# A change to a kernel

A Trainium2 kernel in raw Bass. Each change is traced through the code before it is run; then its result is given, and at the end why.

## The inputs

From the reference program:

~~~python
kernel_name = 'mk_gnn_preln_d4_gnn_r32_75fcd3'
~~~

The reference program's inputs, by name, type and shape:

~~~text
x: float32 [3125, 128]
src: int32 [100000]
dst: int32 [100000]
edge_type_16: int32 [100000]
edge_weight: float32 [100000]
L0_gnn_beta: float32 [1]
L0_gnn_eps: float32 [1]
L1_gnn_W1: float32 [128, 128]
L1_gnn_att_src1: float32 [4, 32]
L1_gnn_att_dst1: float32 [4, 32]
L1_gnn_b1: float32 [128]
L1_gnn_W2: float32 [128, 128]
L1_gnn_att_src2: float32 [4, 32]
L1_gnn_att_dst2: float32 [4, 32]
L1_gnn_b2: float32 [128]
L2_gnn_W: float32 [3, 128, 128]
L2_gnn_b: float32 [3, 128]
L2_gnn_gamma: float32 [3, 128]
L2_gnn_beta: float32 [3, 128]
L3_gnn_rel_weights: float32 [16, 128, 128]
L3_gnn_w_lin: float32 [128, 128]
L3_gnn_b_lin: float32 [128]
~~~

## The kernel

This version passes the check below. Parts that the changes do not touch are left out, as marked.

~~~python
from contextlib import ExitStack, contextmanager
import concourse.bass as bass
from concourse import mybir
FP32 = mybir.dt.float32
I32 = mybir.dt.int32
BF16 = mybir.dt.bfloat16
ALU = mybir.AluOpType
ACT = mybir.ActivationFunctionType
AX = mybir.AxisListType
P = 128
N_NODES, D = 3125, 128
N_EDGES = 100000
NT = -(-N_NODES // P)
NPAD = NT * P
LAST_ROWS = N_NODES - (NT - 1) * P
NC_ = -(-N_EDGES // P)
FULL_CHUNKS = N_EDGES // P
TAIL = N_EDGES - FULL_CHUNKS * P
CB = -(-NC_ // P)
NPAIRS = NC_ + NT - 1
G = 4
R = 4
U = R * G
B = 8
BITS = 12
BIT = 2.0 ** 50
ITERS = -(-NPAIRS // U)
NPP = CB * P
NPAIRS_PAD = ITERS * U
HEADS, HC = 4, 32
GROW = D + HEADS
GROW3 = GROW + 3 * HEADS
L0_ROW = D + 2
N_RELS = 16
EPS = 1e-5
# ... lines 36 to 41 stand in the diff
    def __call__(self, ins):
        self.n += 1
        ins.then_inc(self.sem, 1)
        self.eng.wait_ge(self.sem, self.base + self.n)
@contextmanager
def phase(nc):
    sems = []
    with ExitStack() as ctx:
        def give_back():
            for s in sems:
                nc.sync.sem_clear(s)
                nc.release_semaphore(s)
        ctx.callback(give_back)
        def sb(name, shape, dt=FP32):
            return ctx.enter_context(nc.sbuf_tensor(f"{name}_{nc.next_id()}", shape, dt))
        def ps(name, shape, dt=FP32):
            return ctx.enter_context(nc.psum_tensor(f"{name}_{nc.next_id()}", shape, dt))
        def sem(name, for_pool_dma=False):
            s = nc.alloc_semaphore(f"{name}_{nc.next_id()}")
            if not for_pool_dma:
                sems.append(s)
            return s
        yield sb, ps, sem, (lambda: ctx.enter_context(nc.Block()))
def bc(ap, n):
    return ap.unsqueeze(len(ap.shape)).to_broadcast([*ap.shape, n])
def mid(ap, n):
    return ap.unsqueeze(1).to_broadcast([ap.shape[0], n, ap.shape[1]])
def at(i, n=1):
    return bass.ds(i, n)
FETCH_BLOCK = 256
def loop(eng, n):
    eng.addr_align(FETCH_BLOCK)
    return eng.Fori(0, n)
def setup(nc, a, m):
    with phase(nc) as (sb, ps, sem, block_):
        raw = [sb(f"raw{k}", [P, CB, P], I32) for k in range(3)]
        w_raw = sb("w_raw", [P, CB, P])
        rec = sb("rec", [P, CB, 4, P])
# ... lines 80 to 88 left out
        below = sb("below", [P, NC_ - 1])
# ... lines 90 to 96 left out
        tile_all_i, tile_all = sb("tile_all_i", [P, NPP], I32), sb("tile_all", [P, NPP])
        tile_first = sb("tile_first", [1, NPP])
        last_pair, last_pair_i = sb("last_pair", [P, 1]), sb("last_pair_i", [P, 1], I32)
        hi_i = sb("hi_i", [P, NPP], I32)
        psum = ps("tp", [P, 2, 4, P])
        made, loaded, ends_in, cleared = sem("made"), sem("loaded"), sem("ends_in"), sem("cleared")
        keyed, spread, coded = sem("keyed"), sem("spread"), sem("coded")
        chunks_known, recs_in, pairs_in = sem("chunks_known"), sem("recs_in", True), sem("pairs_in")
        rec_ready, tile_ready, tile_out, row_in = sem("rec_ready"), sem("tile_ready"), sem("tile_out"), sem("row_in")
        word = sb("word", [1, 1 + NPP // G])
        ends_known, rows_spread = sem("ends_known"), sem("rows_spread")
        stored, local, turned, taken, d_, b_in = sem("stored"), sem("local"), sem("turned"), sem("taken"), sem("d"), sem("b_in")
        block = block_()
# ... lines 110 to 160 left out
        def _(dve):
# ... lines 162 to 211 left out
            for b in range(CB):
                last = v.tensor_scalar(rec_pair[:, b, P:2 * P], rec_pair[:, b, P:2 * P], tile_128[:, b:b + 1], None, ALU.subtract)
                step(last)
            v.nop().then_inc(local, 1)
            for b in range(CB):
                dve.wait_ge(turned, 2 * b + 1)
                q = psum[:, 0, :, :]
                cols = slice(b * P, b * P + P)
# ... lines 220 to 223 left out
                v.tensor_scalar(m.ev_pair[:, cols], q[:, 2, :], m.beta[:, 0:1], None, ALU.mult).then_inc(taken, 1)
                dve.wait_ge(turned, 2 * b + 2)
                step(v.tensor_copy(m.src_col[:, cols], psum[:, 1, 0, :]))
                v.tensor_copy(m.ev_col[:, cols], psum[:, 1, 1, :]).then_inc(taken, 1)
# ... lines 228 to 232 left out
        def _(pe):
            pe.wait_ge(local, 1)
            pe.wait_ge(rec_ready, 1)
            for b in range(CB):
                if b:
                    pe.wait_ge(taken, 2 * b - 1)
                for k in range(4):
                    last = nc.tensor.transpose(psum[:, 0, k, :], rec_pair[:, b, k * P:(k + 1) * P], m.ident[:, :])
                last.then_inc(turned, 1)
                if b:
                    pe.wait_ge(taken, 2 * b)
                nc.tensor.transpose(psum[:, 1, 0, :], rec[:, b, 0, :], m.ident[:, :])
                nc.tensor.transpose(psum[:, 1, 1, :], ev[:, b, :], m.ident[:, :]).then_inc(turned, 1)
def source_softmax(nc, m):
    blocks = -(-NC_ // B)
# ... lines 248 to 250 left out
    with phase(nc) as (sb, ps, sem, block_):
# ... lines 252 to 254 left out
        unit = sb("unit", [P, 1])
        onehot = sb("onehot", [P, 2, B, P])
        same = sb("same", [P, 2, B, P], BF16)
        mx, below, ex, mates, per_mate, share = (sb(n, [P, 2, B]) for n in ("mx", "below", "ex", "mates", "per_mate", "share"))
        hi1 = sb("hi1", [P, 2, B, NT])
        moved = sb("moved", [P, 2, B, 3 * NT])
        chunk_max = sb("chunk_max", [P, B, NT])
        block_max, new_max, block_sum = sb("block_max", [P, NT]), sb("new_max", [P, NT]), sb("block_sum", [P, NT])
        gap, shrink = sb("gap", [P, B + 1, NT]), sb("shrink", [P, B + 1, NT])
        scaled = sb("scaled", [P, B, NT])
        alike = ps("alike", [P, 2, B, P])
        psum = ps("node", [P, 2, B, P])
# ... lines 267 to 274 stand in the diff
                for tile in (left[b], right[b]):
                    sp.dma_start(tile[1:, :], m.bits_dram[:, at(blk * (B * P), B * P)]).then_inc(bits_in[b], 16)
                sp.dma_start(values[b][:, :], m.values_dram[:, at(blk * (B * P), B * P)]).then_inc(bits_in[b], 16)
            load(0, 0)
            load(1, 1)
            sp.wait_ge(laid, 1)
            load(2, 0)
            with loop(sp, blocks // 2) as i:
                for b in range(2):
                    blk = i * 2 + b
                    sp.wait_ge(laid, blk + 2)
                    sp.nop(nofuse=True)
                    load(blk + 3, 1 - b)
        @block.vector
        def _(dve):
# ... lines 290 to 296 left out
            v.memset(m.seg_max[:, :], -BIG).then_inc(d_, 1)
            def place(n, b):
                v.tensor_tensor(onehot[:, b, :, :], mid(m.iota[:, :], B), bc(m.lo_col[:, at(n * B, B)], P), ALU.is_equal)
            def begin(n, b):
                cols = at(n * B, B)
                v.tensor_tensor(hi1[:, b, :, :], mid(m.iota[:, 0:NT], B), bc(m.hi_col[:, cols], NT), ALU.is_equal)
                dve.wait_ge(laid, n + 1)
                v.tensor_reduce(mx[:, b, :], alike[:, b, :, :], AX.X, ALU.max).then_inc(peaked, 1)
                dve.wait_ge(peaked, n + 1)
                v.tensor_tensor(below[:, b, :], m.ev_col[:, cols], mx[:, b, :], ALU.subtract).then_inc(gap1, 1)
            def complete(n, b):
# ... lines 308 to 311 left out
                v.tensor_tensor(share[:, b, :], mx[:, b, :], per_mate[:, b, :], ALU.mult).then_inc(shared, 1)
                v.tensor_tensor(moved[:, b, :, 0:NT], hi1[:, b, :, :], bc(ex[:, b, :], NT), ALU.mult)
                dve.wait_ge(shared, n * 2 + 2)
                v.tensor_tensor(moved[:, b, :, NT:W2], hi1[:, b, :, :], bc(share[:, b, :], NT), ALU.mult).then_inc(ready, 1)
# ... lines 316 to 320 left out
            with loop(dve, blocks // 2) as i:
                for b in range(2):
# ... lines 323 to 333 left out
                    v.tensor_tensor(gap[:, B, :], m.seg_max[:, :], new_max[:, :], ALU.subtract).then_inc(gap2, 1)
# ... lines 335 to 343 left out
        def _(act):
            def weigh(n, b):
# ... lines 346 to 349 left out
                nc.scalar.activation(ex[:, b, :], below[:, b, :], ACT.Exp).then_inc(exp1, 1)
# ... lines 351 to 361 left out
        def _(pe):
            def lay(b, loads):
                pe.wait_ge(bits_in[b], loads)
                for half in range(2):
                    cols = slice(half * 512, (half + 1) * 512)
                    out = alike[:, b, half * 4:half * 4 + 4, :].rearrange("p u e -> p (u e)")
                    nc.tensor.matmul(out, ones3[:, :], values[b][:, cols], start=True, stop=False, skip_group_check=True)
                    for u in range(half * 4, half * 4 + 4):
                        c = slice(u * P, (u + 1) * P)
                        last = nc.tensor.matmul(alike[:, b, u, :], left[b][:, c], right[b][:, c], start=False, stop=True, skip_group_check=True)
                last.then_inc(laid, 1)
            def move(n, b):
                pe.wait_ge(ready, n + 1)
                for u in range(B):
                    last = nc.tensor.matmul(psum[:, b, u, 0:3 * NT], onehot[:, b, u, :], moved[:, b, u, :], start=True, stop=True)
                last.then_inc(summed, 1)
# ... lines 378 to 381 left out
            lay(0, 96)
            move(0, 0)
            with loop(pe, blocks // 2) as i:
                for b in range(2):
                    blk = i * 2 + b
# ... lines 387 to 392 stand in the diff
        sq = sb("sq", [P, NT, D])
        d_, var_ready, root = sem("d"), sem("var_ready"), sem("root")
        block = block_()
        @block.vector
        def _(dve):
            v = nc.vector
            step = Chain(dve, d_)
            step(v.tensor_reduce(total[:, :], m.x[:, :, :], AX.X, ALU.add))
            step(v.tensor_scalar(total[:, :], total[:, :], 1.0 / D, None, ALU.mult))
            step(v.tensor_tensor(out[:, :, 0:D], m.x[:, :, :], bc(total[:, :], D), ALU.subtract))
            step(v.tensor_tensor(sq[:, :, :], out[:, :, 0:D], out[:, :, 0:D], ALU.mult))
            step(v.tensor_reduce(var[:, :], sq[:, :, :], AX.X, ALU.add))
            v.tensor_scalar(var[:, :], var[:, :], 1.0 / D, EPS, ALU.mult, ALU.add).then_inc(var_ready, 1)
            dve.wait_ge(root, 1)
# ... lines 407 to 410 left out
        def _(act):
            act.wait_ge(var_ready, 1)
            nc.scalar.activation(var[:, :], var[:, :], ACT.Sqrt).then_inc(root, 1)
def l0_table(nc, m):
    with phase(nc) as (sb, ps, sem, block_):
        sq, rows = sb("sq", [P, NT, D]), sb("rows", [P, NT, L0_ROW])
        norm, den = sb("norm", [P, NT]), sb("den", [P, NT])
        d_, n2, root, ready, out = sem("d"), sem("n2"), sem("root"), sem("ready"), sem("out")
        block = block_()
        @block.vector
        def _(dve):
# ... lines 422 to 427 left out
            dve.wait_ge(root, 1)
# ... lines 429 to 432 left out
            v.tensor_tensor(rows[:, :, 0:D], m.h[:, :, :], bc(den[:, :], D), ALU.mult).then_inc(ready, 1)
        @block.scalar
        def _(act):
            act.wait_ge(n2, 1)
            nc.scalar.activation(norm[:, :], norm[:, :], ACT.Sqrt).then_inc(root, 1)
        @block.sync
        def _(sp):
            sp.wait_ge(ready, 1)
            sp.dma_start(m.l0_dram.rearrange("(t p) w -> p t w", p=P), rows[:, :, :]).then_inc(out, 16)
            sp.wait_ge(out, 16)
# ... lines 443 to 447 left out
    for gi in range(ITERS * R):
# ... lines 449 to 454 left out
def edge_sum(nc, m, table, index=None, weight=None, mode="plain"):
    with phase(nc) as (sb, ps, sem, block_):
# ... lines 457 to 466 left out
        total = ps("total", [P, 8 * 512])
# ... lines 468 to 471 left out
        cleared, placed, termed, weighed, hot, summed, scaled_up, closed, d_ = (sem(n) for n in (
            "cleared", "placed", "termed", "weighed", "hot", "summed", "scaled_up", "closed", "d"))
        block = block_()
        if gathers:
            @block.gpsimd
            def _(pool):
                fetch_groups(nc, pool, index, table, ring, fetched, summed if mode == "plain" else scaled_up)
        else:
            @block.sync
            def _(sp):
                with loop(sp, ITERS) as i:
                    for g in range(R):
                        sp.wait_ge(scaled_up, i * R + g + 1)
                        sp.nop(nofuse=True)
                        sp.dma_start(ring[:, g * G:(g + 1) * G, :],
                                     table[at((i * R + g) * (G * P), G * P), :].rearrange("(u p) w -> p u w", p=P)).then_inc(fetched[g], 16)
# ... lines 488 to 599 left out
        row_no, hit, which = sb("row_no", [P, G, HEADS]), sb("hit", [P, G, HEADS]), sb("which", [P, G, HEADS])
# ... lines 601 to 605 left out
        upto = sb("upto", [P, HEADS, NPAIRS_PAD])
        spread = ps("spread", [P, 2, 2, HEADS * P])
# ... lines 608 to 610 left out
        ring_free, placed, hot, spr, red, noted, flip, turned, made, counted, d_ = (
            sem(n) for n in ("ring_free", "placed", "hot", "spr", "red", "noted", "flip", "turned", "made", "counted", "d"))
        block = block_()
        @block.gpsimd
        def _(pool):
            nc.gpsimd.iota(row_no[:, :, :], [[-NTERM, G], [-1, HEADS]], 0, 1, allow_small_or_imprecise_dtypes=True).then_inc(counted, 1)
            fetch_groups(nc, pool, m.src_pair, m.gat_dram, ring, fetched, ring_free)
# ... lines 618 to 722 left out
def gat_expand(nc, m):
    with phase(nc) as (sb, ps, sem, block_):
        W = 2 * HEADS
# ... lines 726 to 732 left out
        placed, hot, flip, turn, expd, noted, made, d_ = (sem(n) for n in ("placed", "hot", "flip", "turn", "expd", "noted", "made", "d"))
        block = block_()
# ... lines 735 to 796 left out
        psum = ps("flip", [P, 2, 4, P])
        flipped, taken = sem("flipped"), sem("taken")
        block = block_()
        groups = [range(t, min(t + 4, NT)) for t in range(0, NT, 4)]
        @block.tensor
        def _(pe):
            for g, tiles in enumerate(groups):
                if g >= 2:
                    pe.wait_ge(taken, g - 1)
                for k, t in enumerate(tiles):
                    last = nc.tensor.transpose(psum[:, g % 2, k, :], src[:, t, 0:D], m.ident[:, :])
                last.then_inc(flipped, 1)
        @block.scalar
        def _(act):
            for g, tiles in enumerate(groups):
                act.wait_ge(flipped, g + 1)
                n = len(tiles)
                nc.scalar.activation(dst[:, tiles[0] * P:(tiles[0] + n) * P].rearrange("p (k e) -> p k e", k=n),
                                     psum[:, g % 2, 0:n, :], ACT.Copy).then_inc(taken, 1)
def project(nc, m, weight, out, scale=None):
    with phase(nc) as (sb, ps, sem, block_):
        w = sb("w", [P, D])
        psum = ps("proj", [P, 4, 512])
        w_in, done, taken = sem("w_in"), sem("done"), sem("taken")
        block = block_()
        @block.sync
        def _(sp):
            sp.dma_start(w[:, :], weight).then_inc(w_in, 16)
        @block.tensor
        def _(pe):
            pe.wait_ge(w_in, 16)
            for t in range(NT):
                if t >= 4:
                    pe.wait_ge(taken, t - 3)
                nc.tensor.matmul(psum[:, t % 4, 0:D], m.hT[:, t * P:(t + 1) * P], w[:, :], start=True, stop=True).then_inc(done, 1)
        @block.scalar
        def _(act):
            for t in range(NT):
                act.wait_ge(done, t + 1)
                kw = {} if scale is None else {"scale": scale[:, t:t + 1]}
                nc.scalar.activation(out[:, t, 0:D], psum[:, t % 4, 0:D], ACT.Copy, **kw).then_inc(taken, 1)
def store_table(nc, table, rows):
    with phase(nc) as (sb, ps, sem, block_):
        out = sem("out")
        block = block_()
        @block.sync
        def _(sp):
            sp.dma_start(table.rearrange("(t p) w -> p t w", p=P), rows).then_inc(out, 16)
            sp.wait_ge(out, 16)
# ... lines 846 to 850 left out
        d_, ready, root = sem("d"), sem("ready"), sem("root")
        block = block_()
# ... lines 853 to 869 left out
        def _(act):
            act.wait_ge(ready, 1)
            nc.scalar.activation(safe[:, :], safe[:, :], ACT.Sqrt).then_inc(root, 1)
def gat_layer(nc, m, weight, att_src, att_dst, bias):
    flip_nodes(nc, m, m.h, m.hT)
    rows = m.acc2
    with phase(nc) as (sb0, ps0, sem0, block0):
        hw = sb0("hw", [P, NT, D])
        project(nc, m, weight, hw)
        with phase(nc) as (sb, ps, sem, block_):
            att = [sb(f"att{k}", [P, D]) for k in range(2)]
            prod = sb("prod", [P, NT, D])
            parts = sb("parts", [P, NT, 3, HEADS], BF16)
            rest, back = sb("rest", [P, NT, HEADS]), sb("back", [P, NT, HEADS])
            att_in, d_ = sem("att_in"), sem("d")
            block = block_()
            @block.sync
            def _(sp):
                for k, v in enumerate((att_src, att_dst)):
                    sp.dma_start(att[k][:, :], row_of(v.rearrange("h c -> (h c)"))).then_inc(att_in, 16)
# ... lines 890 to 904 left out
    with phase(nc) as (sb, ps, sem, block_):
        tmp, own = sb("tmp", [P, NT, HEADS]), sb("own", [P, NT, HEADS])
        d_, ready, exped = sem("d"), sem("ready"), sem("exped")
        block = block_()
# ... lines 909 to 919 left out
        def _(act):
            act.wait_ge(ready, 1)
            nc.scalar.activation(m.own[:, :, :], own[:, :, :], ACT.Exp).then_inc(exped, 1)
    gat_expand(nc, m)
    with nc.sbuf_tensor(f"ex_parts_{nc.next_id()}", [P, NPAIRS_PAD, 3 * HEADS], BF16) as m.ex_parts:
        with phase(nc) as (sb, ps, sem, block_):
            d_, ready, exped = sem("d"), sem("ready"), sem("exped")
# ... lines 927 to 932 left out
            def _(dve):
# ... lines 934 to 938 left out
                v.tensor_scalar(exp_, exp_, 0.0, None, ALU.min).then_inc(ready, 1)
# ... lines 940 to 947 left out
            def _(act):
                act.wait_ge(ready, 1)
                nc.scalar.activation(exp_, exp_, ACT.Exp).then_inc(exped, 1)
        edge_sum(nc, m, m.rows_dram, mode="heads")
    with phase(nc) as (sb, ps, sem, block_):
        b_row, neg = sb("b_row", [P, D]), sb("neg", [P, NT, D])
        b_in, d_, ready, exped = sem("b_in"), sem("d"), sem("ready"), sem("exped")
        block = block_()
        @block.sync
        def _(sp):
            sp.dma_start(b_row[:, :], row_of(bias)).then_inc(b_in, 16)
        @block.vector
        def _(dve):
# ... lines 961 to 965 left out
            for h in range(HEADS):
                cols = slice(h * HC, (h + 1) * HC)
# ... lines 968 to 971 left out
            step(v.tensor_tensor(m.h[:, :, :], m.h[:, :, :], mid(b_row[:, :], NT), ALU.add))
            v.tensor_scalar(neg[:, :, :], m.h[:, :, :], 0.0, None, ALU.min).then_inc(ready, 1)
# ... lines 974 to 977 left out
        def _(act):
            act.wait_ge(ready, 1)
            nc.scalar.activation(neg[:, :, :], neg[:, :, :], ACT.Exp).then_inc(exped, 1)
def add_to_x(nc, m, src):
    with phase(nc) as (sb, ps, sem, block_):
        block = block_()
# ... lines 984 to 1017 stand in the diff
                step(v.scalar_tensor_tensor(m.lastT[:, :], m.hT[:, :], par[:, 0:1], m.lastT[:, :], ALU.add, ALU.add))
            for k, (s, e) in enumerate(pieces):
                step(v.bn_stats(stats[:, k, :], m.lastT[:, s:e]))
            step(v.bn_aggr(mv[:, :], stats[:, :, :].rearrange("p k s -> p (k s)")))
            v.tensor_scalar(scale[:, :], mv[:, 1:2], EPS, None, ALU.add).then_inc(var_ready, 1)
            dve.wait_ge(root, 1)
            step(v.reciprocal(scale[:, :], scale[:, :]))
# ... lines 1025 to 1034 stand in the diff
        rows = sb("rows", [P, 2, N_RELS, D])
        psum = ps("rel", [P, 2, 4, 512])
        w_in, done, taken = sem("w_in"), sem("done"), sem("taken")
        out = [sem("out0"), sem("out1")]
        block = block_()
        table = m.rel_dram.rearrange("(r t p) f -> t p r f", r=N_RELS, p=P)
        @block.sync
        def _(sp):
            sp.dma_start(w[:, :, :], rel_weights.rearrange("r i h -> i r h")).then_inc(w_in, 16)
            for t in range(NT):
                sp.wait_ge(taken, 4 * (t + 1))
                sp.dma_start(table[t], rows[:, t % 2, :, :]).then_inc(out[t % 2], 16)
            for k in range(2):
                sp.wait_ge(out[k], 16 * ((NT + 1 - k) // 2))
        @block.tensor
        def _(pe):
            pe.wait_ge(w_in, 16)
            for t in range(NT):
                for g in range(4):
                    if t >= 2:
                        pe.wait_ge(taken, 4 * (t - 2) + g + 1)
                    nc.tensor.matmul(psum[:, t % 2, g, :], m.hT[:, t * P:(t + 1) * P],
                                     w[:, 4 * g:4 * g + 4, :].rearrange("p r f -> p (r f)"), start=True, stop=True).then_inc(done, 1)
        @block.scalar
        def _(act):
            for t in range(NT):
                if t >= 2:
                    act.wait_ge(out[t % 2], 16 * (t // 2))
                for g in range(4):
                    act.wait_ge(done, 4 * t + g + 1)
                    nc.scalar.activation(rows[:, t % 2, 4 * g:4 * g + 4, :].rearrange("p r f -> p (r f)"),
                                         psum[:, t % 2, g, :], ACT.Copy).then_inc(taken, 1)
def rgcn_finish(nc, m, b_lin, out_dram):
    with phase(nc) as (sb, ps, sem, block_):
        b_row = sb("b_row", [P, D])
        b_in, d_, ready, tanhed, final, out = (sem(n) for n in ("b_in", "d", "ready", "tanhed", "final", "out"))
        block = block_()
        @block.sync
        def _(sp):
            sp.dma_start(b_row[:, :], row_of(b_lin)).then_inc(b_in, 16)
            sp.wait_ge(final, 1)
            sp.dma_start(out_dram[0:(NT - 1) * P, :].rearrange("(t p) f -> p t f", p=P), m.x[:, 0:NT - 1, :]).then_inc(out, 16)
            sp.dma_start(out_dram[(NT - 1) * P:, :], m.x[0:LAST_ROWS, NT - 1, :]).then_inc(out, 16)
            sp.wait_ge(out, 32)
        @block.vector
        def _(dve):
# ... lines 1081 to 1085 left out
            v.tensor_tensor(m.acc[:, :, 0:D], m.acc[:, :, 0:D], mid(b_row[:, :], NT), ALU.add).then_inc(ready, 1)
            dve.wait_ge(tanhed, 1)
            v.tensor_tensor(m.x[:, :, :], m.x[:, :, :], m.acc[:, :, 0:D], ALU.add).then_inc(final, 1)
        @block.scalar
        def _(act):
            act.wait_ge(ready, 1)
            nc.scalar.activation(m.acc[:, :, 0:D], m.acc[:, :, 0:D], ACT.Tanh).then_inc(tanhed, 1)
class Memory:
    pass
def gnn_kernel(nc, a, out_dram, stop=99):
    m = Memory()
    with ExitStack() as ctx:
        def sb(name, shape, dt=FP32):
            return ctx.enter_context(nc.sbuf_tensor(name, shape, dt))
        m.iota, m.ident = sb("iota", [P, P]), sb("ident", [P, P])
        m.pcol = sb("pcol", [P, 1])
        m.beta, m.eps1 = sb("beta", [P, 1]), sb("eps1", [P, 1])
        m.x, m.h = sb("x", [P, NT, D]), sb("h", [P, NT, D])
        m.acc, m.acc2 = sb("acc", [P, NT, GROW]), sb("acc2", [P, NT, GROW3])
        m.dinv, m.cnt_inv = sb("dinv", [P, NT]), sb("cnt_inv", [P, NT])
        m.src_pair, m.rel_pair = sb("src_pair", [P, NPP], I32), sb("rel_pair", [P, NPP], I32)
        m.loc_pair, m.w1 = sb("loc_pair", [P, NPP]), sb("w1", [P, NPP, 2])
        m.tile_row = sb("tile_row", [1, NPP], I32)
        m.fresh = sb("fresh", [P, NPP])
        m.end_row = sb("end_row", [1, P], I32)
        m.word_row = sb("word_row", [1, 1 + NPP // G], I32)
        def dram(name, shape, dt=FP32):
            return nc.dram_tensor(name, shape, dt, kind="Internal").ap()
        m.rec_dram = dram("rec_dram", [NPP, 4 * P])
# ... lines 1115 to 1121 stand in the diff
                return early.enter_context(nc.sbuf_tensor(name, shape, FP32))
            m.src_col, m.ev_col, m.hi_col, m.lo_col = (sb0(n, [P, NPP]) for n in ("src_col", "ev_col", "hi_col", "lo_col"))
# ... lines 1124 to 1134 stand in the diff
                def sb1(name, shape):
                    return middle.enter_context(nc.sbuf_tensor(name, shape, FP32))
                m.a_src, m.a_dst, m.top, m.own = (sb1(n, [P, NT, HEADS]) for n in ("a_src", "a_dst", "top", "own"))
                m.am = sb1("am", [P, NT, 2 * HEADS])
                m.as_pair, m.ex_pair = sb1("as_pair", [P, NPP * HEADS]), sb1("ex_pair", [P, NPP * HEADS])
                m.am_pair = sb1("am_pair", [P, (G + NPAIRS_PAD) * 2 * HEADS])
                layernorm_relu(nc, m, m.h)
                gat_layer(nc, m, a["L1_gnn_W1"], a["L1_gnn_att_src1"], a["L1_gnn_att_dst1"], a["L1_gnn_b1"])
                gat_layer(nc, m, a["L1_gnn_W2"], a["L1_gnn_att_src2"], a["L1_gnn_att_dst2"], a["L1_gnn_b2"])
                add_to_x(nc, m, m.h[:, :, :])
# ... lines 1145 to 1150 stand in the diff
                    gcn_layer(nc, m, l, a["L2_gnn_W"][l], a["L2_gnn_b"][l], a["L2_gnn_gamma"][l], a["L2_gnn_beta"][l])
                flip_nodes(nc, m, m.hT[:, :].rearrange("p (t n) -> p t n", t=NT), m.h[:, :, :].rearrange("p t f -> p (t f)"))
                add_to_x(nc, m, m.h[:, :, :])
        layernorm_relu(nc, m, m.h)
        flip_nodes(nc, m, m.h, m.hT)
        rgcn_table(nc, m, a["L3_gnn_rel_weights"])
        project(nc, m, a["L3_gnn_w_lin"], m.acc2)
        edge_sum(nc, m, m.rel_dram, index=m.rel_pair)
# ... lines 1159 to 1177 left out
~~~

## The check

Each version is built for the chip and then run in the instruction-level simulator with its race detector on. The run must end, and the outputs must be finite and agree with the reference within bounds. A version can fail by a data race, a semaphore race, a deadlock, NaN or inf, wrong values, a read of memory that it has not written, or a refusal by the build. The simulator fills memory that was never written with NaN and refuses most reads of bytes that still belong to an earlier tile.

## Change 1, to the kernel above

~~~diff
--- before.py
+++ after.py
@@ -36,6 +36,12 @@
 BIG = 2.0 ** 100
 PAD_NODE = NPAD - 1
 FAR = 1 << 20
+NCELLS = NT * NT
+NCH = -(-(NC_ + NCELLS) // P) * P
+BB = 8
+RING = 2 * BB
+SELECT = 20
+NOWHERE = 1 << 20
 class Chain:
     def __init__(self, eng, sem, base=0):
         self.eng, self.sem, self.n, self.base = eng, sem, 0, base
@@ -267,8 +273,12 @@
         bits_in = [sem("bits_in0"), sem("bits_in1")]
         made, laid, peaked, gap1, exp1, shared, ready, summed, gap2, exp2, d_ = (sem(n) for n in (
             "made", "laid", "peaked", "gap1", "exp1", "shared", "ready", "summed", "gap2", "exp2", "d"))
+        moved_on = [sem(f"moved_on{g}", True) for g in range(R)]
         block = block_()
         K = 9
+        @block.gpsimd
+        def _(pool):
+            sort_edges(nc, m, pool, moved_on)
         @block.sync
         def _(sp):
             def load(blk, b):
@@ -387,6 +397,287 @@
                     pe.wait_ge(exp1, blk + 2)
                     lay(1 - b, (i + b) * 48 + 96)
                     move(blk + 1, 1 - b)
+def cells(nc, m):
+    KB = NCH // P
+    with phase(nc) as (sb, ps, sem, block_):
+        tile_all_i, tile_all = sb("tile_all_i", [P, NPP], I32), sb("tile_all", [P, NPP])
+        tile_col_i, tile_col = sb("tile_col_i", [P, CB], I32), sb("tile_col", [P, CB])
+        later, later_b = sb("later", [P, P]), sb("later_b", [P, P], BF16)
+        ones, ones_b = sb("ones", [P, P]), sb("ones_b", [P, 1], BF16)
+        of_tile = sb("of_tile", [P, CB, NT], BF16)
+        tile_of = sb("tile_of", [P, NPP])
+        before = sb("before", [P, CB * (CB + 1) // 2, P], BF16)
+        hi_i, hi, inside, lo = sb("hi_i", [P, NPP], I32), sb("hi", [P, NPP]), sb("inside", [P, NPP]), sb("lo", [P, NPP])
+        strip = sb("strip", [P, NPP, NT], BF16)
+        counts = sb("counts", [P, CB, NT], BF16)
+        size, size_i, chunks, upto, base, base128 = (sb("size", [NT, NT]), sb("size_i", [NT, NT], I32), sb("chunks", [NT, NT]),
+                                                     sb("upto", [NT, NT]), sb("base", [NT, NT]), sb("base128", [NT, NT]))
+        spread_base = sb("spread_base", [NT, NT, NT])
+        first = sb("first", [P, CB, NT])
+        row = [r.rearrange("p t f -> p (t f)")[0:1, 0:P * NT] for r in (m.acc[:, :, :], m.acc2[:, :, :])]
+        prod = sb("prod", [P, 2, SELECT * NT])
+        slot, slot_i, chunk_of = tile_all, hi_i, lo
+        kcol = sb("kcol", [P, KB])
+        cell = sb("cell", [P, KB])
+        scratch = m.h[:, :, :].rearrange("p t f -> p (t f)")
+        cell_all, spare, below = scratch[:, 0:NCH], scratch[0:1, NCH:2 * NCH], scratch[:, 0:NCELLS]
+        empty = m.keep[:, 0:NCH * 3 // 4]
+        psum = ps("rank", [P, 8, 512])
+        tiles_in, numbered, split, totalled, counted, sized, summed, based, spread, offs, taken, ranked, select, d_ = (
+            sem(n) for n in ("tiles_in", "numbered", "split", "totalled", "counted", "sized", "summed", "based", "spread", "offs",
+                             "taken", "ranked", "select", "d"))
+        first_ready, first_out, cell_ready, cell_out, cells_in, blank, blanked = (
+            sem(n) for n in ("first_ready", "first_out", "cell_ready", "cell_out", "cells_in", "blank", "blanked"))
+        row_in = [sem("row_in0"), sem("row_in1")]
+        block = block_()
+        groups = [range(j, min(j + SELECT, P * b + P)) for b in range(CB) for j in range(P * b, P * b + P, SELECT)]
+        per_block = -(-P // SELECT)
+        @block.gpsimd
+        def _(pool):
+            nc.gpsimd.iota(spare.rearrange("p (k r) -> p k r", r=RING), [[0, NCH // RING], [1, RING]], NCELLS, 0,
+                           allow_small_or_imprecise_dtypes=True).then_inc(numbered, 1)
+            nc.gpsimd.iota(kcol[:, :], [[P, KB]], 0, 1, allow_small_or_imprecise_dtypes=True).then_inc(numbered, 1)
+            nc.gpsimd.memset(empty, 1000.0).then_inc(blank, 1)
+        @block.sync
+        def _(sp):
+            with nc.allow_non_contiguous_dma(reason="one number a pair"):
+                sp.dma_start(tile_col_i[:, :], m.tile_dram.rearrange("(b p) -> p b", p=P)).then_inc(tiles_in, 16)
+            sp.dma_start(tile_all_i[:, :], m.tile_dram.rearrange("(o j) -> o j", o=1).to_broadcast([P, NPP])).then_inc(tiles_in, 16)
+            sp.wait_ge(blank, 1)
+            for k in range(4):
+                sp.dma_start(m.cells_dram.rearrange("(q p k) c -> q p (k c)", q=4, p=P)[k], empty).then_inc(blanked, 16)
+            sp.wait_ge(first_ready, 1)
+            sp.dma_start(m.first_dram.rearrange("(b p) t -> p b t", p=P), first[:, :, :]).then_inc(first_out, 16)
+            sp.wait_ge(first_out, 16)
+            for b in range(CB):
+                if b >= 2:
+                    sp.wait_ge(ranked, per_block * (b - 1))
+                sp.dma_start(row[b % 2], m.first_dram[b * P:(b + 1) * P, :].rearrange("(o p) t -> o (p t)", o=1)).then_inc(row_in[b % 2], 16)
+            sp.wait_ge(cell_ready, 1)
+            with nc.allow_non_contiguous_dma(reason="one number a chunk"):
+                sp.dma_start(m.cell_dram.rearrange("(b p) -> p b", p=P), cell[:, :]).then_inc(cell_out, 16)
+            sp.wait_ge(cell_out, 16)
+            sp.dma_start(cell_all, m.cell_dram.rearrange("(o k) -> o k", o=1).to_broadcast([P, NCH])).then_inc(cells_in, 16)
+            sp.wait_ge(blanked, 64)
+        @block.vector
+        def _(dve):
+            v = nc.vector
+            step = Chain(dve, d_)
+            step(v.memset(ones[:, :], 1.0))
+            step(v.memset(ones_b[:, :], 1.0))
+            step(v.tensor_scalar(later[:, :], m.iota[:, :], m.pcol[:, 0:1], None, ALU.is_gt))
+            step(v.tensor_copy(later_b[:, :], later[:, :]))
+            step(v.tensor_scalar(hi_i[:, :], m.src_pair[:, :], 7, None, ALU.arith_shift_right))
+            step(v.tensor_copy(hi[:, :], hi_i[:, :]))
+            step(v.tensor_copy(lo[:, :], m.src_pair[:, :]))
+            step(v.scalar_tensor_tensor(m.rec[:, :, 0], hi[:, 0:NPAIRS_PAD], float(P), lo[:, 0:NPAIRS_PAD], ALU.mult, ALU.subtract))
+            step(v.tensor_copy(m.rec[:, :, 1], m.loc_pair[:, 0:NPAIRS_PAD]))
+            step(v.tensor_copy(m.rec[:, :, 2], m.w1[:, 0:NPAIRS_PAD, 0]))
+            step(v.tensor_scalar(inside[:, :], m.loc_pair[:, :], 0.0, None, ALU.is_ge))
+            step(v.scalar_tensor_tensor(inside[:, :], m.loc_pair[:, :], float(P), inside[:, :], ALU.is_lt, ALU.mult))
+            step(v.scalar_tensor_tensor(hi[:, :], hi[:, :], 1.0, inside[:, :], ALU.add, ALU.mult))
+            step(v.tensor_scalar(hi[:, :], hi[:, :], -1.0, None, ALU.add))
+            v.tensor_tensor(strip[:, :, :], mid(m.iota[:, 0:NT], NPP), bc(hi[:, :], NT), ALU.is_equal).then_inc(split, 1)
+            dve.wait_ge(tiles_in, 32)
+            step(v.tensor_copy(tile_col[:, :], tile_col_i[:, :]))
+            step(v.tensor_copy(tile_all[:, :], tile_all_i[:, :]))
+            for b in range(CB):
+                step(v.tensor_scalar(of_tile[:, b, :], m.iota[:, 0:NT], tile_col[:, b:b + 1], None, ALU.is_equal))
+            step(v.tensor_scalar(tile_of[:, :], tile_all[:, :], m.pcol[:, 0:1], None, ALU.is_equal))
+            for b in range(CB):
+                cols = slice(b * P, (b + 1) * P)
+                for c in range(b):
+                    step(v.tensor_scalar(before[:, b * (b + 1) // 2 + c, :], tile_all[:, cols], tile_col[:, c:c + 1], None, ALU.is_equal))
+                step(v.scalar_tensor_tensor(before[:, b * (b + 1) // 2 + b, :], tile_all[:, cols], tile_col[:, b:b + 1], later[:, :], ALU.is_equal, ALU.mult))
+            dve.wait_ge(totalled, 1)
+            v.tensor_copy(counts[:, :, :], psum[:, 0, 0:CB * NT].rearrange("p (b t) -> p b t", t=NT)).then_inc(counted, 1)
+            dve.wait_ge(sized, 1)
+            step(v.tensor_scalar(size[:, :], psum[0:NT, 1, 0:NT], float(P - 1), None, ALU.add))
+            step(v.tensor_copy(size_i[:, :], size[:, :]))
+            step(v.tensor_scalar(size_i[:, :], size_i[:, :], 7, None, ALU.arith_shift_right))
+            step(v.tensor_copy(chunks[:, :], size_i[:, :]))
+            step(v.tensor_scalar(chunks[:, :], chunks[:, :], 1.0, None, ALU.max))
+            v.tensor_tensor_scan(upto[:, :], ones[0:NT, 0:NT], chunks[:, :], 0.0, ALU.mult, ALU.add).then_inc(summed, 1)
+            dve.wait_ge(summed, 2)
+            step(v.tensor_tensor(base[:, :], upto[:, :], chunks[:, :], ALU.subtract))
+            step(v.tensor_tensor(base[:, :], base[:, :], psum[0:NT, 2, 0:1].to_broadcast([NT, NT]), ALU.add))
+            step(v.tensor_scalar(base128[:, :], base[:, :], float(P), None, ALU.mult))
+            v.tensor_tensor(spread_base[:, :, :], bc(m.ident[0:NT, 0:NT], NT), mid(base[:, :], NT), ALU.mult).then_inc(based, 1)
+            dve.wait_ge(offs, 1)
+            v.tensor_copy(first[:, :, :], psum[:, 3, 0:CB * NT].rearrange("p (b t) -> p b t", t=NT)).then_inc(first_ready, 1)
+            dve.wait_ge(numbered, 2)
+            dve.wait_ge(spread, 1)
+            pieces = psum[:, 4:6, :].rearrange("p b n -> p (b n)")[:, 0:NCELLS]
+            for b in range(KB):
+                step(v.tensor_scalar(below, pieces, kcol[:, b:b + 1], None, ALU.is_le, ALU.add, accum_out=cell[:, b:b + 1]))
+            v.tensor_scalar(cell[:, :], cell[:, :], -1.0, None, ALU.add).then_inc(cell_ready, 1)
+            for g, js in enumerate(groups):
+                cols, n = slice(js[0], js[-1] + 1), len(js)
+                dve.wait_ge(ranked, g + 1)
+                v.tensor_tensor(prod[:, g % 2, 0:n * NT], psum[:, 6 + g % 2, 0:n * NT],
+                                strip[:, cols, :].rearrange("p j t -> p (j t)"), ALU.mult).then_inc(taken, 1)
+                dve.wait_ge(taken, g + 1)
+                v.tensor_reduce(slot[:, cols], prod[:, g % 2, 0:n * NT].rearrange("p (j t) -> p j t", t=NT), AX.X, ALU.add).then_inc(select, 1)
+            dve.wait_ge(select, len(groups))
+            step(v.tensor_copy(slot_i[:, :], slot[:, :]))
+            step(v.tensor_copy(slot[:, :], slot_i[:, :]))
+            step(v.tensor_scalar(slot_i[:, :], slot_i[:, :], 7, None, ALU.arith_shift_right))
+            step(v.tensor_copy(chunk_of[:, :], slot_i[:, :]))
+            step(v.scalar_tensor_tensor(slot[:, :], chunk_of[:, :], -float(P), slot[:, :], ALU.mult, ALU.add))
+            step(v.scalar_tensor_tensor(slot[:, :], slot[:, :], float(NCH), chunk_of[:, :], ALU.mult, ALU.add))
+            step(v.tensor_scalar(slot[:, :], slot[:, :], -float(NOWHERE), None, ALU.add))
+            step(v.tensor_tensor(slot[:, :], slot[:, :], inside[:, :], ALU.mult))
+            step(v.tensor_scalar(slot[:, :], slot[:, :], float(NOWHERE), None, ALU.add))
+            step(v.tensor_copy(m.place[:, :], slot[:, 0:NPAIRS_PAD]))
+            dve.wait_ge(cells_in, 16)
+            dve.wait_ge(blanked, 64)
+            step(v.memset(m.keep[:, :], 0.0))
+            step(v.tensor_tensor(m.keep[:, 1:NCH], cell_all[:, 1:], cell_all[:, 0:NCH - 1], ALU.is_equal))
+            step(v.tensor_tensor(spare, spare, cell_all[0:1, :], ALU.subtract))
+            step(v.tensor_tensor(spare, spare, m.keep[0:1, 1:NCH + 1], ALU.mult))
+            step(v.tensor_tensor(spare, spare, cell_all[0:1, :], ALU.add))
+            step(v.tensor_copy(m.home_row[:, :], spare))
+        @block.tensor
+        def _(pe):
+            pe.wait_ge(split, 1)
+            for b in range(CB):
+                for t in range(NT):
+                    last = nc.tensor.matmul(psum[:, 0, b * NT + t:b * NT + t + 1], strip[:, b * P:(b + 1) * P, t], ones_b[:, :], start=True, stop=True)
+            last.then_inc(totalled, 1)
+            pe.wait_ge(counted, 1)
+            for b in range(CB):
+                last = nc.tensor.matmul(psum[0:NT, 1, 0:NT], of_tile[:, b, :], counts[:, b, :], start=b == 0, stop=b == CB - 1)
+            last.then_inc(sized, 1)
+            pe.wait_ge(summed, 1)
+            nc.tensor.matmul(psum[0:NT, 2, 0:1], later[0:NT, 0:NT], upto[:, NT - 1:NT], start=True, stop=True).then_inc(summed, 1)
+            pe.wait_ge(based, 1)
+            for b in range(CB):
+                out = psum[:, 3, b * NT:(b + 1) * NT]
+                for c in range(b + 1):
+                    nc.tensor.matmul(out, before[:, b * (b + 1) // 2 + c, :], counts[:, c, :], start=c == 0, stop=False)
+                last = nc.tensor.matmul(out, tile_of[0:NT, b * P:(b + 1) * P], base128[:, :], start=False, stop=True)
+            last.then_inc(offs, 1)
+            flat = spread_base[:, :, :].rearrange("p a b -> p (a b)")
+            nc.tensor.matmul(psum[:, 4, :], ones[0:NT, :], flat[:, 0:512], start=True, stop=True)
+            nc.tensor.matmul(psum[:, 5, 0:NCELLS - 512], ones[0:NT, :], flat[:, 512:], start=True, stop=True).then_inc(spread, 1)
+            for g, js in enumerate(groups):
+                b, n = g // per_block, len(js)
+                if g >= 2:
+                    pe.wait_ge(taken, g - 1)
+                out = psum[:, 6 + g % 2, 0:n * NT]
+                nc.tensor.matmul(out, later_b[:, :], strip[:, js[0]:js[-1] + 1, :].rearrange("p j t -> p (j t)"), start=True, stop=False)
+                pe.wait_ge(row_in[b % 2], 16 * (b // 2 + 1))
+                at0 = (js[0] - b * P) * NT
+                last = nc.tensor.matmul(out, ones[0:1, :], row[b % 2][:, at0:at0 + n * NT], start=False, stop=True).then_inc(ranked, 1)
+def sort_edges(nc, m, pool, moved):
+    for gi in range(ITERS * R):
+        g = gi % R
+        if gi >= R:
+            pool.wait_ge(moved[g], 16 * G * (gi // R))
+        for j in range(gi * G, gi * G + G):
+            pool.indirect_dma_start(m.cells_dram[:, :], bass.IndirectOffsetOnAxis(ap=m.place[:, j:j + 1], axis=0), m.rec[:, j, :], None,
+                                    bounds_check=P * NCH - 1, oob_is_err=False).then_inc(moved[g], 16)
+    for g in range(R):
+        pool.wait_ge(moved[g], 16 * G * ITERS)
+def build_dense(nc, m):
+    TURNS = NCH // RING
+    with phase(nc) as (sb, ps, sem, block_):
+        rec = sb("rec", [P, NCH + RING, 3])
+        unit = sb("unit", [P, 1])
+        minus_lo = sb("minus_lo", [P, 2, BB])
+        place, keep = sb("place", [P, 2, BB, 2]), sb("keep", [P, 2, BB])
+        away = sb("away", [P, 2, BB, P])
+        from_, to = sb("from", [P, 2, BB, P]), sb("to", [P, 2, BB, P])
+        acc = sb("acc", [P, 2, BB, P])
+        psum = ps("cell", [P, 2, BB, P])
+        rec_in, ready, lo_in, apart, from_hot, placed, kept, to_hot, done, added = (
+            sem(n) for n in ("rec_in", "ready", "lo_in", "apart", "from_hot", "placed", "kept", "to_hot", "done", "added"))
+        out = [sem("out0"), sem("out1")]
+        block = block_()
+        @block.sync
+        def _(sp):
+            sp.dma_start(rec[:, 0:NCH, :], m.cells_dram.rearrange("(p k) c -> p k c", p=P)).then_inc(rec_in, 16)
+            sp.wait_ge(ready, 1)
+            with loop(sp, TURNS) as i:
+                for b in range(2):
+                    for u in range(BB):
+                        k = (i * 2 + b) * BB + u
+                        home = sp.value_load(m.home_row[0:1, at(k)], min_val=0, max_val=NCELLS + RING - 1)
+                        sp.wait_ge(added, k + 2 * BB + 2)
+                        sp.nop(nofuse=True)
+                        sp.dma_start(m.a_dram[at(home), :, :].rearrange("o s d -> s (o d)"), acc[:, b, u, :]).then_inc(out[b], 16)
+            for b in range(2):
+                sp.wait_ge(out[b], 16 * BB * (TURNS + 1))
+        @block.scalar
+        def _(act):
+            def mark(n, b):
+                nc.scalar.activation(minus_lo[:, b, :], rec[:, at(n * BB, BB), 0], ACT.Copy).then_inc(lo_in, 1)
+                act.wait_ge(lo_in, n + 1)
+                act.nop(nofuse=True)
+                for u in range(BB):
+                    last = nc.scalar.activation(away[:, b, u, :], m.iota[:, :], ACT.Square, bias=minus_lo[:, b, u:u + 1])
+                last.then_inc(apart, 1)
+                act.wait_ge(apart, n + 1)
+                act.nop(nofuse=True)
+                act.wait_ge(done, n + 1)
+                act.nop(nofuse=True)
+                nc.scalar.activation(from_[:, b, :, :], away[:, b, :, :], ACT.Relu, bias=unit[:, 0:1], scale=-1.0).then_inc(from_hot, 1)
+            act.wait_ge(ready, 1)
+            act.wait_ge(rec_in, 16)
+            mark(0, 0)
+            mark(1, 1)
+            with loop(act, TURNS) as i:
+                for b in range(2):
+                    mark(i * 2 + b + 2, b)
+        @block.vector
+        def _(dve):
+            v = nc.vector
+            def begin(n, b):
+                v.tensor_copy(place[:, b, :, :], rec[:, at(n * BB, BB), 1:3]).then_inc(placed, 1)
+            def hot(b, u):
+                return v.tensor_scalar(to[:, b, u, :], m.iota[:, :], place[:, b, u, 0:1], place[:, b, u, 1:2], ALU.is_equal, ALU.mult)
+            v.memset(unit[:, :], 1.0)
+            v.memset(acc[:, :, :, :], 0.0).then_inc(added, 1)
+            v.memset(rec[:, NCH:, :], 1000.0).then_inc(ready, 1)
+            v.sem_inc(added, 2 * BB)
+            v.sem_inc(done, 2)
+            for b in range(2):
+                v.sem_inc(out[b], 16 * BB)
+            dve.wait_ge(rec_in, 16)
+            for b in range(2):
+                begin(b, b)
+                dve.wait_ge(placed, b + 1)
+                for u in range(BB):
+                    last = hot(b, u)
+                last.then_inc(to_hot, 1)
+            with loop(dve, TURNS) as i:
+                for b in range(2):
+                    n = i * 2 + b
+                    v.tensor_copy(keep[:, b, :], m.keep[:, at(n * BB, BB)]).then_inc(kept, 1)
+                    begin(n + 2, b)
+                    dve.wait_ge(kept, n + 1)
+                    dve.wait_ge(placed, n + 3)
+                    dve.wait_ge(done, n + 3)
+                    dve.wait_ge(out[b], i * (16 * BB) + 16 * BB)
+                    for u in range(BB):
+                        last = hot(b, u)
+                        if u == BB - 1:
+                            last.then_inc(to_hot, 1)
+                        dve.wait_ge(added, n * BB + 2 * BB + u + 1)
+                        before = acc[:, b, u - 1, :] if u else acc[:, 1 - b, BB - 1, :]
+                        v.scalar_tensor_tensor(acc[:, b, u, :], before, keep[:, b, u:u + 1], psum[:, b, u, :], ALU.mult, ALU.add).then_inc(added, 1)
+        @block.tensor
+        def _(pe):
+            pe.wait_ge(ready, 1)
+            with loop(pe, TURNS) as i:
+                for b in range(2):
+                    n = i * 2 + b
+                    pe.wait_ge(from_hot, n + 1)
+                    pe.wait_ge(to_hot, n + 1)
+                    pe.wait_ge(added, n * BB + BB + 1)
+                    for u in range(BB):
+                        last = nc.tensor.matmul(psum[:, b, u, :], from_[:, b, u, :], to[:, b, u, :], start=True, stop=True)
+                    last.then_inc(done, 1)
 def layernorm_relu(nc, m, out):
     with phase(nc) as (sb, ps, sem, block_):
         total, var = sb("total", [P, NT]), sb("var", [P, NT])
@@ -984,34 +1275,81 @@
         @block.vector
         def _(dve):
             nc.vector.tensor_tensor(m.x[:, :, :], m.x[:, :, :], src, ALU.add)
-def gcn_layer(nc, m, l, weight, b, gamma, beta):
-    project(nc, m, weight, m.acc2, scale=m.dinv)
-    store_table(nc, m.gcn_dram[l], m.acc2[:, :, 0:D])
-    edge_sum(nc, m, m.gcn_dram[l], index=m.src_pair, weight=m.w1)
-    with phase(nc) as (sb, ps, sem, block_):
-        d_ = sem("d")
+def dinv_along(nc, m):
+    with phase(nc) as (sb, ps, sem, block_):
+        diag, ones = sb("diag", [P, NT, P]), sb("ones", [P, P])
+        psum = ps("along", [P, 7 * 512])
+        d_, ready, done = sem("d"), sem("ready"), sem("done")
         block = block_()
         @block.vector
         def _(dve):
-            nc.vector.tensor_tensor(m.acc[:, :, 0:D], m.acc[:, :, 0:D], bc(m.dinv[:, :], D), ALU.mult).then_inc(d_, 1)
-    flip_nodes(nc, m, m.acc, m.hT)
-    with phase(nc) as (sb, ps, sem, block_):
+            v = nc.vector
+            v.memset(ones[:, :], 1.0)
+            v.tensor_tensor(diag[:, :, :], mid(m.ident[:, :], NT), bc(m.dinv[:, :], P), ALU.mult).then_inc(ready, 1)
+            dve.wait_ge(done, 1)
+            v.tensor_copy(m.dinv_row[:, :], psum[:, 0:NPAD])
+        @block.tensor
+        def _(pe):
+            pe.wait_ge(ready, 1)
+            flat = diag[:, :, :].rearrange("p t d -> p (t d)")
+            for b in range(7):
+                cols = slice(b * 512, min(b * 512 + 512, NPAD))
+                last = nc.tensor.matmul(psum[:, cols], ones[:, :], flat[:, cols], start=True, stop=True)
+            last.then_inc(done, 1)
+STRIPS = 5
+def gcn_layer(nc, m, l, weight, b, gamma, beta):
+    with phase(nc) as (sb, ps, sem, block_):
+        w, xl = sb("w", [P, D]), sb("xl", [P, NT, D])
+        strip = sb("strip", [P, STRIPS, NT, P])
         par = sb("par", [P, 3])
         pieces = [(s, min(s + 512, N_NODES)) for s in range(0, N_NODES, 512)]
         stats, mv = sb("stats", [P, len(pieces), 6]), sb("mv", [P, 2])
         scale, shift = sb("scale", [P, 1]), sb("shift", [P, 1])
-        p_in, d_, var_ready, root = sem("p_in"), sem("d"), sem("var_ready"), sem("root")
-        block = block_()
+        total = ps("total", [P, 8 * 512])
+        w_in, p_in, done, taken, used, d_, var_ready, root = (
+            sem(n) for n in ("w_in", "p_in", "done", "taken", "used", "d", "var_ready", "root"))
+        strip_in = [sem(f"strip_in{k}") for k in range(STRIPS)]
+        block = block_()
+        blocks = [slice(k * 512, min(k * 512 + 512, NPAD)) for k in range(7)]
+        from_strip = m.a_dram[0:NCELLS, :, :].rearrange("(T t) s d -> t s T d", t=NT)
         @block.sync
         def _(sp):
+            sp.dma_start(w[:, :], weight).then_inc(w_in, 16)
             with nc.allow_non_contiguous_dma(reason="a number a partition"):
                 for k, v in enumerate((b, gamma, beta)):
                     sp.dma_start(par[:, k:k + 1], v.unsqueeze(1)).then_inc(p_in, 16)
+            for t in range(NT):
+                if t >= STRIPS:
+                    sp.wait_ge(used, t - STRIPS + 1)
+                sp.dma_start(strip[:, t % STRIPS, :, :], from_strip[t]).then_inc(strip_in[t % STRIPS], 16)
+        @block.tensor
+        def _(pe):
+            pe.wait_ge(w_in, 16)
+            for t in range(NT):
+                if t >= 4:
+                    pe.wait_ge(taken, t - 3)
+                nc.tensor.matmul(total[:, t % 4 * 512:t % 4 * 512 + D], m.hT[:, t * P:(t + 1) * P], w[:, :], start=True, stop=True).then_inc(done, 1)
+            pe.wait_ge(taken, NT)
+            for t in range(NT):
+                pe.wait_ge(strip_in[t % STRIPS], 16 * (t // STRIPS + 1))
+                into = strip[:, t % STRIPS, :, :].rearrange("p T d -> p (T d)")
+                for cols in blocks:
+                    last = nc.tensor.matmul(total[:, cols], xl[:, t, :], into[:, cols], start=t == 0, stop=t == NT - 1)
+                last.then_inc(used, 1)
+        @block.scalar
+        def _(act):
+            for t in range(NT):
+                act.wait_ge(done, t + 1)
+                nc.scalar.activation(xl[:, t, :], total[:, t % 4 * 512:t % 4 * 512 + D], ACT.Copy, scale=m.dinv[:, t:t + 1]).then_inc(taken, 1)
+            act.wait_ge(var_ready, 1)
+            nc.scalar.activation(scale[:, :], scale[:, :], ACT.Sqrt).then_inc(root, 1)
         @block.vector
         def _(dve):
             v = nc.vector
             step = Chain(dve, d_)
             dve.wait_ge(p_in, 48)
+            dve.wait_ge(used, NT)
+            step(v.tensor_tensor(m.hT[:, :], total[:, 0:NPAD], m.dinv_row[:, :], ALU.mult))
             if l == 0:
                 step(v.tensor_scalar(m.lastT[:, :], m.hT[:, :], par[:, 0:1], None, ALU.add))
             else:
@@ -1025,10 +1363,6 @@
             step(v.tensor_tensor(scale[:, :], scale[:, :], par[:, 1:2], ALU.mult))
             step(v.tensor_scalar(m.hT[:, :], m.lastT[:, :], mv[:, 0:1], scale[:, 0:1], ALU.subtract, ALU.mult))
             step(v.tensor_scalar(m.hT[:, :], m.hT[:, :], par[:, 2:3], 0.0, ALU.add, ALU.max))
-        @block.scalar
-        def _(act):
-            act.wait_ge(var_ready, 1)
-            nc.scalar.activation(scale[:, :], scale[:, :], ACT.Sqrt).then_inc(root, 1)
 def rgcn_table(nc, m, rel_weights):
     with phase(nc) as (sb, ps, sem, block_):
         w = sb("w", [P, N_RELS, D])
@@ -1115,7 +1449,8 @@
         m.bits_dram, m.values_dram = dram("bits_dram", [BITS, NPP * P], BF16), dram("values_dram", [3, NPP * P], BF16)
         m.l0_dram, m.gat_dram = dram("l0_dram", [NPAD, L0_ROW]), dram("gat_dram", [NPAD, GROW3])
         m.rows_dram, m.rel_dram = dram("rows_dram", [NPAIRS_PAD * P, GROW]), dram("rel_dram", [N_RELS * NPAD, D])
-        m.gcn_dram = [dram(f"gcn_dram{l}", [NPAD, D]) for l in range(3)]
+        m.first_dram, m.cell_dram = dram("first_dram", [NPP, NT]), dram("cell_dram", [NCH])
+        m.cells_dram, m.a_dram = dram("cells_dram", [P * NCH, 3]), dram("a_dram", [NCELLS + RING, P, P])
         m.tile_dram, m.end_dram = dram("tile_dram", [NPP], I32), dram("end_dram", [P], I32)
         with ExitStack() as early:
             def sb0(name, shape):
@@ -1124,11 +1459,17 @@
             m.ev_pair = sb0("ev_pair", [P, NPP])
             m.seg_max, m.seg_sum = sb0("seg_max", [P, NT]), sb0("seg_sum", [P, NT])
             setup(nc, a, m)
+            m.rec = sb0("rec", [P, NPAIRS_PAD, 3])
+            m.place = early.enter_context(nc.sbuf_tensor("place", [P, NPAIRS_PAD], I32))
+            m.keep = sb0("keep", [P, NCH + RING])
+            m.home_row = early.enter_context(nc.sbuf_tensor("home_row", [1, NCH], I32))
+            cells(nc, m)
             source_softmax(nc, m)
             layernorm_relu(nc, m, m.h)
             l0_table(nc, m)
             edge_sum(nc, m, m.l0_dram, index=m.src_pair, mode="source")
             l0_finish(nc, m)
+            build_dense(nc, m)
         m.hT = sb("hT", [P, NPAD])
         if stop > 1:
             with ExitStack() as middle:
@@ -1145,6 +1486,8 @@
         if stop > 2:
             with ExitStack() as late:
                 m.lastT = late.enter_context(nc.sbuf_tensor("lastT", [P, NPAD], FP32))
+                m.dinv_row = late.enter_context(nc.sbuf_tensor("dinv_row", [P, NPAD], FP32))
+                dinv_along(nc, m)
                 layernorm_relu(nc, m, m.h)
                 flip_nodes(nc, m, m.h, m.hT)
                 for l in range(3):
~~~

### Trace

1. Hunks in order.
 - Constants: NCELLS=625, NCH=11·128=1408, BB=8, RING=16, SELECT=20.
 - `source_softmax`: a gpsimd stream runs `sort_edges` on four `moved_on` semaphores.
 - New `cells` (eight PSUM banks), `sort_edges` and `build_dense` (four banks).
 - `dinv_along` is new; `gcn_layer` is rewritten with `total` (eight banks), `strip` (5 slots) and `xl`.
 - The old Sqrt stream moves into the new scalar stream.
 - DRAM: `first_dram`, `cell_dram`, `cells_dram`, `a_dram` replace `gcn_dram`.
 - SBUF: `rec`, `place`, `keep`, `home_row` (early), `dinv_row` (late). New calls go with them.

2. Space in `cells`, bytes per partition.
 - The outer tensors give 1036+25600+13200+14400+200+10752+7168+7168+512+900 = 80936.
 - Early ones add 14336+3584+200 = 18120. `rec` 9792, `place` 3264, `keep` 5696 and `home_row` 5632 bring 123440.
 - The phase: 7168+56+768+514+350+3584+7168+14336+44800+350+600+2500+700+4000+88 = 86982.
 - The sum is 210422 against 224 KiB less 16 KiB, about 208 KiB. That leaves about 2,400 bytes, and rounding some 45 tensors up to 32 bytes costs at most about 1400. It fits, narrowly.
 - GCN phase: 80936+12800·3+512+12800+64000 is about 196.7 kB, so it fits too.

3. Do the chunks fit? Each cell takes max(1, ceil(size/128)), so the total is at most 100096/128+625 = 1407, within 1408. `cells_dram` has 180224 rows; "(q p k) c" gives k=352 and 1056 columns, matching `empty = m.keep[:, 0:NCH * 3 // 4]`.

4. Index arithmetic.
 - `later[p,f]` is f>p, so bank 2 is the exclusive sum over destination tiles, and `upto - chunks` the one over source tiles.
 - `spread_base` summed over partitions is base[a][b].
 - `cell` counts bases ≤ k, minus 1. Bases strictly increase because of `ALU.max` with 1.
 - `before` on the diagonal is times `later`; blocks c<b are whole. The last matmul of each group adds base·128.
 - Slot becomes (slot mod 128)·1408 + chunk, matching the read "(p k) c -> p k c".
 - Values stay below 2^24, so fp32 is exact. Counts ≤128 are exact in bf16.
 - Outside edges get 1048576, above the `bounds_check` of 180223.

5. PSUM groups in `cells`.
 - Bank 0 holds single start=True matmuls that do not accumulate.
 - Bank 3 opens one group after another, never two at once; finished data is kept, because `first_mm` clears bits and not data, as the Trainium skill's PSUM page says.
 - Ranking uses bank 6+g%2, 500 columns. PE at g=2 waits taken≥1, so the multiply of g=0 has read the bank. The last group, g=48, waits 47.
 - DVE reads banks 3, 4 and 5 after `offs` and `spread`, while PE is in 6 and 7. No bank is shared at once.

6. Row buffers. `sp` for b=2 waits ranked≥7; groups per block are ceil(128/20)=7, so block 0 is ranked and `row_in[0]` was already at 16. PE waits 16·(b//2+1). At b=6: ranked≥35, row_in 64. Each row semaphore has one load in flight. `row` takes 3200 floats of `m.acc` (3300) and `m.acc2` (3600).

7. Aliases in `m.h`. `below` is columns 0:625, and `cell_all` lands there only after `cell_ready`, which follows chained steps. `spare` is columns 1408:2816, written by gpsimd and covered by `dve.wait_ge(numbered, 2)`. `keep` is zeroed after `dve.wait_ge(blanked, 64)`. Nothing else overlaps.

8. Is `m.w1[..., 0]` written before `cells` reads it? The `m.w1` writer is in left-out lines. Four channels come back from the transposes in setup beside `m.ev_pair`, but the printed code does not show the `w1` line. This remains open. The same holds for padding pairs being outside their tile.

9. `sort_edges`: gi=4 waits `moved[0]`≥64, gi=203 waits 64·50=3200, and the end waits 3264. Four transfers share a semaphore, but the waits are for the full sum with no later increments pending. Do the scatters collide? Each edge has its own slot, and the repeated NOWHERE rows are dropped. Blanking finished in the earlier phase. The only doubt is whether the detector treats a scatter as the whole tensor.

10. `build_dense`, seeds: added=1+16, done=2, out=128.
 - PE n=0 waits added≥9; n=2 waits 25, so all eight sums of n=0 are done. Each half is two banks, so DVE and PE stay apart.
 - DVE at n=0 waits done≥3, which is PE's block 0; at n=175 it waits 178 = 2+176.
 - Act `mark(177)` waits done≥178, reached; it reads rec 1416:1424, filled by the memset of `rec[:, NCH:, :]`.
 - `to_hot` for n=2 comes from loop n=0. No cycle.
 - Can PE's increment meet the wait meant for the seed? PE block 0 needs `from_hot`≥1, from `mark(0)`, which waits for done≥1, the seed. Ordered.

11. Output side. `sp` for k waits added≥k+18: 17 plus its own sum. DVE at turn i waits `out[b]`≥128i+128, all eight stores of the turn before; the new ones cannot be issued yet. At the end the wait is 128·89. `out[b]` is not 0 at its first DMA, against the DMA page's advice, but the seed comes before any store by `added`.

12. Home rows. home[k] is the cell where keep[k+1]=0, else 625+k%16. Scratch row reuse k to k+16 is the same acc slot, ordered by `out`. Trailing blank chunks carry cell 624, and only k=1407 stores it. So all 625 cells are written once. Blanks of 1000 give zeros in `from_` and `to`, hence finite sums.

13. `gcn_layer`. PE t=4 waits taken≥1; then `pe.wait_ge(taken, NT)` closes banks 0–3 before accumulation. Strip t=5 waits used≥1; strip_in reaches 80. Seven groups sit in seven banks, start at t=0. The DVE read follows used≥25. `a_dram` is [T·25+t][s][d], and `xl` as lhsT gives feature × destination, right for hT. Scaling by `dinv_row` matches the removed multiply. Pad nodes now enter with zero weight, so pad `dinv` must be finite; its guard is in left-out lines.

14. `dinv_along`: `ones` is memset without increment, but `ready` rides on the later DVE instruction, and that queue is strict FIFO. `act` and `dve` meet at `var_ready` and `root` as before.

15. Weighing. No fault was found. Among the open points are the unseen `w1` writer, the detector's view of scatters, and the 16 `value_load`s in one loop body. The riskiest new access is the shared scratch row in `a_dram`, closed by `dve.wait_ge(out[b], i * (16 * BB) + 16 * BB)`. The forecast is a pass.

Verdict before the run: it passes the check (chance of passing: 71 in 100).

### Result

The version passed the check. It also gave the right result on a Trainium2 chip.

## Why change 1 passed

A near version failed with a semaphore race:

~~~text
SemaphoreRace: Pool (I-1579) waits for semaphore $158 moved_on0_1522 >= 16, which can be met by Pool (I-1531) (incremented it to 16) and also by Pool (I-1567) (incremented it to 64): on hardware the wait may pass after either.
~~~

From that version to this one:

~~~diff
--- before.py
+++ after.py
@@ -571,11 +571,13 @@
                 last = nc.tensor.matmul(out, ones[0:1, :], row[b % 2][:, at0:at0 + n * NT], start=False, stop=True).then_inc(ranked, 1)
 def sort_edges(nc, m, pool, moved):
-    for j in range(NPAIRS_PAD):
-        if j >= U:
-            pool.wait_ge(moved[j % R], 16 * (j // R - G + 1))
-        pool.indirect_dma_start(m.cells_dram[:, :], bass.IndirectOffsetOnAxis(ap=m.place[:, j:j + 1], axis=0), m.rec[:, j, :], None,
-                                bounds_check=P * NCH - 1, oob_is_err=False).then_inc(moved[j % R], 16)
+    for gi in range(ITERS * R):
+        g = gi % R
+        if gi >= R:
+            pool.wait_ge(moved[g], 16 * G * (gi // R))
+        for j in range(gi * G, gi * G + G):
+            pool.indirect_dma_start(m.cells_dram[:, :], bass.IndirectOffsetOnAxis(ap=m.place[:, j:j + 1], axis=0), m.rec[:, j, :], None,
+                                    bounds_check=P * NCH - 1, oob_is_err=False).then_inc(moved[g], 16)
     for g in range(R):
-        pool.wait_ge(moved[g], 16 * (NPAIRS_PAD // R))
+        pool.wait_ge(moved[g], 16 * G * ITERS)
 def build_dense(nc, m):
     TURNS = NCH // RING
~~~

The easiest place to break is the wait in `sort_edges` that limits how many scatters are in flight (each reads its own columns of `m.rec` and `m.place`, so no slot is reused), where indirect DMAs add 16 each to a shared semaphore. `pool.wait_ge(moved[g], 16 * G * (gi // R))` keeps it right. At gi=4 it asks for 64 on `moved[0]`, the full sum of the four scatters of gi=0, and no fifth increment has been issued. At gi=203 it asks for 3200, again everything issued there.

The near version spread single scatters with `moved[j % R]` and waited `16 * (j // R - G + 1)`. At j=16 that is 16, while j=0, 4, 8 and 12 are all in flight on `moved[0]`. The message fits: I-1531 "incremented it to 16" is likely j=0, and I-1567 "to 64" likely j=12. The wait can pass on increments of a later scatter.

The rule is in the message and in the DMA page: with several DMAs in flight on one semaphore, a partial count does not say which has landed. The final wait is 3264 in both versions. Corruption by the near version on a chip was not run.

The trace in hindsight. The forecast was right. Step 9 decided it: "the waits are for the full sum with no later increments pending", with 64, 3200 and 3264 recounting correctly. Step 2 has one false count: "some 45 tensors" in the `cells` sum. The listed terms cover 58 (19 outer, 11 early, 28 in the phase). At most 31 bytes each gives 1798, still under the about 2,400 left, so its conclusion stands. Step 5 is loose on bank 3: its read waits only for `offs`, so PE may then be writing banks 4 and 5 rather than 6 and 7; no bank is shared either way. The result settles step 9's doubt about how the detector treats the scatters, and step 15's about the `value_load`s. Steps 8 and 13 rested on left-out lines for `m.w1`, the padding pairs and pad `dinv`; the pass and the right chip result show no fault for these inputs.

To carry over. Where several DMAs in flight share one semaphore, list at each wait the increments that are not ordered after it, and check that each one the awaited value leaves out is ordered after those it counts. Otherwise the wait can be met by a later DMA.
